# A change to a kernel

A Trainium2 kernel in raw Bass. Each change is traced through the code before it is run; then its result is given, and at the end why.

## The inputs

From the reference program:

~~~python
kernel_name = 'mk_conv_seq_d4_conv_nhwc768_r2_ee526c'
~~~

The reference program's inputs, by name, type and shape:

~~~text
x: float32 [2, 64, 64, 384]
L0_conv_w1: float32 [2, 8, 48, 48]
L0_conv_b1: float32 [2, 8, 48]
L0_conv_w2: float32 [2, 8, 48, 48]
L0_conv_b2: float32 [2, 8, 48]
L1_conv_ln1_g: float32 [384]
L1_conv_ln1_b: float32 [384]
L1_conv_ln2_g: float32 [384]
L1_conv_ln2_b: float32 [384]
L1_conv_w1: float32 [2, 8, 48, 48]
L1_conv_b1: float32 [2, 8, 48]
L1_conv_w2: float32 [2, 8, 48, 48]
L1_conv_b2: float32 [2, 8, 48]
L1_conv_mlp_w1: float32 [384, 1536]
L1_conv_mlp_b1: float32 [1536]
L1_conv_mlp_w2: float32 [1536, 384]
L1_conv_mlp_b2: float32 [384]
L2_conv_w1r: float32 [48, 48]
L2_conv_w1i: float32 [48, 48]
L2_conv_b1: float32 [48, 2]
L2_conv_w2r: float32 [48, 48]
L2_conv_w2i: float32 [48, 48]
L2_conv_b2: float32 [48, 2]
L3_conv_w1: float32 [8, 48, 48, 2]
L3_conv_b1: float32 [8, 48, 2]
L3_conv_w2: float32 [8, 48, 48, 2]
L3_conv_b2: float32 [8, 48, 2]
~~~

## The kernel

This version passes the check below. Parts that the changes do not touch are left out, as marked.

~~~python
from contextlib import ExitStack
import concourse.bass as bass
from concourse import mybir
ALU = mybir.AluOpType
ACT = mybir.ActivationFunctionType
F32 = mybir.dt.float32
F32R = mybir.dt.float32r
P = 128
BATCH, SIDE, CHANNELS = 2, 64, 384
BLOCKS, BLOCK = 8, 48
PAIR = 2 * BLOCK
PAIRS = CHANNELS // PAIR
HALF = SIDE // 2
HIDDEN = 4 * CHANNELS
KC, HC = CHANNELS // P, HIDDEN // P
TOKENS = 4 * P
TILES = BATCH * SIDE * SIDE // TOKENS
LAG = 2
WPART = 2 * CHANNELS
WPARTS = KC * HIDDEN // WPART
LAMBDA = 0.01
ONE_ROW = SIDE + BLOCK
ONE_GELU = 8.0
LN_EPS = 1e-5
LAYERS = 4
SPAN = BATCH * HALF
CHAN = 8
CHUNKS = BLOCK // CHAN
TWINS = CHUNKS // 2
PIECES = ((0, 0), (0, 1), (1, 1), (1, 0))
ROWCHUNK = 8
ROWCHUNKS = SIDE // ROWCHUNK
PARTS = 4
PART_ROWS = SIDE // PARTS
COLS = 8
RING = CHUNKS
AHEAD = 3
STATS = PAIRS + 1
SIGNS = 5
# ... lines 40 to 42 left out
ROWS = ONE_ROW + 1
MIX = SIDE + BLOCK
SECOND, BIAS = ROWS, ROWS + PAIR
W_COLS = BIAS + 1
MINUS = ROWS
READY_SECOND = MINUS + BLOCK
READY_BIAS = READY_SECOND + PAIR
W_ALL = READY_BIAS + 1
W_STEPS = 6
class Layer:
    def __init__(self, index, kh, forward, inverse, act, shrink, norm):
        self.index, self.kh, self.forward, self.inverse = index, kh, forward, inverse
        self.act, self.shrink, self.norm = act, shrink, norm
        self.full = kh == SIDE
        self.spread = 2 * BATCH if self.full else BATCH
        self.first_rows = 1 if self.full else 0
        sizes = [6, 8, 8, 8, 8, 8, 8, 6, 6] if self.full else [16] * 4
        starts = [sum(sizes[:n]) for n in range(len(sizes))]
        self.groups = list(zip(starts, sizes))
        self.n = len(sizes)
# ... lines 63 to 65 left out
    def column(self, slot):
        if slot >= SPAN:
            return slot - SPAN, C_D2B
        return slot, C_D2A if slot < BATCH else C_D2
LAYER = [Layer(0, SIDE, 1.0, 1.0 / SIDE, ACT.Relu, True, False),
         Layer(1, HALF, 1.0 / SIDE, 1.0, ACT.Gelu, False, True),
         Layer(2, SIDE, 1.0 / SIDE, 1.0, ACT.Relu, True, False),
         Layer(3, SIDE, 1.0 / SIDE, 1.0, ACT.Relu, True, False)]
SEGMENTS = [(0, BLOCKS), (BLOCKS, 2 * BLOCKS), (2 * BLOCKS, 4 * BLOCKS)]
UNITS = LAYERS * PAIRS
def layer_of(g):
    return LAYER[g // BLOCKS]
def groups_before(g):
    return sum(LAYER[n // BLOCKS].n for n in range(g))
def spread_before(g):
    return sum(LAYER[n // BLOCKS].n * LAYER[n // BLOCKS].spread for n in range(g))
def shrunk_before(g):
    return sum(LAYER[n // BLOCKS].n for n in range(g) if LAYER[n // BLOCKS].shrink)
def buffer_of(unit):
    return unit % 3 if unit < 2 * PAIRS else (unit - 2 * PAIRS) % 3
def uses_before(unit):
    return sum(buffer_of(n) == buffer_of(unit) for n in range(unit))
def rows_at(g, t):
    if not layer_of(g).full:
        return [(g - 2, 2 * t), (g - 2, 2 * t + 1)]
    if t == layer_of(g).n - 1:
        return [(g - 1, 0)]
    return [(g - 2, t + 1)] if t < ROWCHUNKS - 1 else []
def leads(g):
    return any(g == first for first, _ in SEGMENTS)
def z_before(g, k=0):
    return sum(TWINS * (2 if leads(n) else 4) for n in range(g)) + k * (2 if leads(g) else 4)
def z_shared_before(g, k=0):
    return sum(2 * TWINS for n in range(g) if leads(n)) + (2 * k if leads(g) else 0)
def at_slot(order, t):
    return [k for k, slot in enumerate(order) if slot == t]
def iterate(engine, count, body):
    body(0, False)
    with engine.Fori(1, count - 1) as i:
        body(i, False)
    body(count - 1, True)
def first_of(i):
    return isinstance(i, int) and i == 0
def wait_past(engine, semaphore, value):
    if not isinstance(value, int) or value > 0:
        engine.wait_ge(semaphore, value)
def build(nc, x, consts, spectral, lncols, ln1, cols, w1, w2, b2, out):
    with ExitStack() as ctx:
        def sb(name, shape):
            return ctx.enter_context(nc.sbuf_tensor(name, shape, F32))
        def sbr(name, shape):
            return ctx.enter_context(nc.sbuf_tensor(name, shape, F32R))
        def sem(name):
            return ctx.enter_context(nc.semaphore(name))
        after = [nc.dram_tensor(f"after_{n}", (BATCH, SIDE * SIDE, CHANNELS), F32).ap() for n in range(4)]
# ... lines 121 to 137 left out
        with ExitStack() as scope:
            def sb(name, shape, dtype=F32):
                return scope.enter_context(nc.sbuf_tensor(name, shape, dtype))
            xs.extend([sb("xs1", [P, SIDE, PAIR]), sb("xs2", [P, SIDE, PAIR])])
            with nc.sbuf_tensor("wraw", [P, WPART], F32) as wraw:
# ... lines 143 to 149 left out
            clamp = sb("clamp", [P, COLS * BLOCK])
# ... lines 151 to 153 left out
        with ExitStack() as scope:
            def sb(name, shape, dtype=F32):
                return scope.enter_context(nc.sbuf_tensor(name, shape, dtype))
# ... lines 157 to 159 left out
            with nc.sbuf_tensor("w1raw", [P, KC * HIDDEN], F32) as w1raw:
# ... lines 161 to 163 left out
            g = sb("g", [P, 2, TOKENS])
            sb("rest", [P, SIDE * PAIR - KC * HIDDEN - CHANNELS - 2 * TOKENS])
            xm = sb("xm", [P, 2, 4, CHANNELS])
            mt = sb("mt", [P, KC, TOKENS])
            sb("rest2", [P, SIDE * STATS * 6 + RING * CHAN * SIDE - 2 * 4 * CHANNELS - KC * TOKENS])
            with nc.sbuf_tensor("w2raw", [P, KC * HIDDEN], F32) as w2raw:
                pass
            w2l = sb("w2l", [P, KC * HIDDEN], F32R)
            w2h = sb("w2h", [P, KC * HIDDEN], F32R)
            gl = sb("gl", [P, 4, TOKENS], F32R)
            xh = sb("xh", [P, 2, 4, CHANNELS])
            mth[0] = sb("mth0", [P, KC, TOKENS], F32R)
            mtl[0] = sb("mtl0", [P, KC, TOKENS], F32R)
            gh = sb("gh", [P, 4, TOKENS], F32R)
        ps = ctx.enter_context(nc.psum_tensor("ps", [P, 8, 512], F32))
        F1_BANKS, F6_BANKS = (0, 1), (6, 7)
        F2_BANK, M1_BANK, M2_BANK, F5_BANK = 2, 3, 4, 5
        LAST_BANKS = (F5_BANK, M1_BANK)
        LEAD_BANKS = (F1_BANKS, F6_BANKS, F1_BANKS)
        TURN_BANKS, MM1_BANKS, MM2_BANKS = (6, 7), (4, 5), (0, 1, 2, 3)
        s_first, s_second, s_const, s_wts = sem("s_first"), sem("s_second"), sem("s_const"), sem("s_wts")
        x_loaded = [sem(f"x_loaded{n}") for n in range(3)]
        stored = [sem(f"stored{n}") for n in range(3)]
        x_first = sem("x_first")
        w_loaded, w_ready = [sem("w_loaded0"), sem("w_loaded1")], sem("w_ready")
        f1_done, f2_done, m1_done, m2_done = sem("f1_done"), sem("f2_done"), sem("m1_done"), sem("m2_done")
        f5_done, f6_done = sem("f5_done"), sem("f6_done")
        z_ready, zf_ready, h_ready = sem("z_ready"), sem("zf_ready"), sem("h_ready")
        clamped, u_ready, v_ready = sem("clamped"), sem("u_ready"), sem("v_ready")
        res_ready, gap_clear, u_clear = sem("res_ready"), sem("gap_clear"), sem("u_clear")
        u_imag, z_shared = sem("u_imag"), sem("z_shared")
        centred, xn_ready, rows_ready, sum_ready = sem("centred"), sem("xn_ready"), sem("rows_ready"), sem("sum_ready")
        gained, zf_part, u_part, col_ready = sem("gained"), sem("zf_part"), sem("u_part"), sem("col_ready")
# ... lines 197 to 209 left out
        def basis(col, width=P):
            return const[:, col:col + width]
        ident = basis(C_ID)
        LOADS = 16 * BATCH * PARTS
        TURN_AT = 8
        def image(a, b, first, rows, unit):
            i = unit % PAIRS
            return a[b].rearrange("(h w) c -> w h c", w=SIDE)[:, first:first + rows, i * PAIR:(i + 1) * PAIR]
        def residual(g, first, rows):
            n = g % 2
            return xs[buffer_of(g // 2)][:, first:first + rows, n * BLOCK:(n + 1) * BLOCK]
        def spectrum_piece(g, k, j, a, banks):
            first = 2 * k * CHAN + j
            to = z[a * SIDE:(a + 1) * SIDE, g % 2, :, first:first + 2 * CHAN - 1:2]
            data = ps[j * SIDE:(j + 1) * SIDE, banks[0]:banks[1] + 1, :]
            return (to.rearrange("p (k b) c -> p k b c", b=BATCH),
                    data.rearrange("p b (c a k) -> p a k b c", a=2, k=HALF)[:, a])
        def channels(g, k):
            first = g % 2 * BLOCK + k * CHAN
            return xs[buffer_of(g // 2)][:, :, first:first + CHAN].rearrange("p h c -> p c h")
        def tile_view(a, b, n):
            return a[b].rearrange("(n j w) c -> w n j c", w=SIDE, j=4)[:, bass.ds(n, 1)].rearrange("w o j c -> w (o j) c")
        block = ctx.enter_context(nc.Block())
        @block.sync
        def _(sp):
            def load_weights(unit):
                layer, i = unit // PAIRS, unit % PAIRS
                if unit >= 2:
                    sp.wait_ge(w_ready, W_STEPS * (unit - 1))
                sp.dma_start(wstage[:, unit % 2, :, :],
                             spectral[layer].rearrange("(g k) p n -> p g k n", k=2)[:, i]
                             ).then_inc(w_loaded[unit % 2], 16)
            def load_rows(unit, b, part, rows=PART_ROWS):
                first = part * PART_ROWS
                sp.dma_start(xs[buffer_of(unit)][b * SIDE:(b + 1) * SIDE, first:first + rows, :],
                             image(layer_in[unit // PAIRS], b, first, rows, unit)
                             ).then_inc(x_loaded[buffer_of(unit)], 16)
            def load_tile(r, n):
                for b in range(BATCH):
                    sp.dma_start(xm[b * SIDE:(b + 1) * SIDE, r], tile_view(after[1], b, n)).then_inc(m_loaded[r], 16)
            def load_unit(unit):
                for part in range(PARTS):
                    for b in range(BATCH):
                        load_rows(unit, b, part)
            def store_unit(unit):
                for part in range(PARTS):
                    sp.wait_ge(res_ready, ROWCHUNKS * (2 * unit + 1) + PART_ROWS // ROWCHUNK * (part + 1))
                    for b in range(BATCH):
                        sp.dma_start(image(layer_out[unit // PAIRS], b, part * PART_ROWS, PART_ROWS, unit),
# ... lines 259 to 264 left out
            def wait_stored(unit):
                sp.wait_ge(stored[buffer_of(unit)], LOADS * (uses_before(unit) + 1))
            def split_loads():
                for m in range(WPARTS):
                    if m:
                        sp.wait_ge(wpart_high, m)
                    sp.dma_start(wraw[:, :], w1[m // 2 * P:(m // 2 + 1) * P, m % 2 * WPART:(m % 2 + 1) * WPART]
                                 ).then_inc(wpart_loaded, 16)
            def units(first, last):
                load_weights(first + 2)
                for unit in range(first, last):
                    if unit == 2 * PAIRS - 1:
                        for n in range(PAIRS, 2 * PAIRS - 1):
                            wait_stored(n)
                        for b in range(BATCH):
                            sp.dma_start(xm[b * SIDE:(b + 1) * SIDE, 0, :, 0:CHANNELS - PAIR],
                                         tile_view(after[1], b, 0)[:, :, 0:CHANNELS - PAIR]).then_inc(m_loaded[0], 16)
                        sp.wait_ge(f2_done, groups_before(2 * BLOCKS))
                        sp.dma_start(w2raw[:, :].rearrange("p (k n) -> p k n", k=HC),
                                     w2.rearrange("(k p) n -> p k n", p=P)).then_inc(w2_loaded, 16)
# ... lines 285 to 342 left out
        def _(pe):
            def f1(g, k):
                L = layer_of(g)
                chunk = CHUNKS * g + 2 * k + 1
                if L.norm and g == BLOCKS:
                    pe.wait_ge(rows_ready, SIDE)
                elif L.norm:
                    pe.wait_ge(xn_ready, chunk - CHUNKS * (BLOCKS + 1) + 1)
                else:
                    pe.wait_ge(xt_ready, chunk + 1 - (CHUNKS * BLOCKS if L.index > 1 else 0))
                free = z_before(g, k - 1 if leads(g) and k == TWINS - 1 else k)
                shared = z_shared_before(g, k - 1 if k == TWINS - 1 else 0)
                if free:
                    pe.wait_ge(z_ready, free)
                if shared:
                    pe.wait_ge(z_shared, shared)
                banks = LEAD_BANKS[k] if leads(g) else F1_BANKS
                if leads(g) and g and k == 1:
                    pe.wait_ge(res_ready, ROWCHUNKS * g)
                for c in range(CHAN):
                    slot, first = (chunk - 1 + c // (CHAN // 2)) % RING, c % (CHAN // 2) * 2
                    for b in range(BATCH):
                        rows = slice(b * SIDE, (b + 1) * SIDE)
                        for j in range(2):
                            mm = pe.matmul(ps[j * SIDE:(j + 1) * SIDE, banks[b], c * SPAN:(c + 1) * SPAN],
                                           xn[rows, slot, first + j, :], const[rows, C_D1:C_D1 + SPAN],
                                           start=True, stop=True)
                mm.then_inc(f1_done, 1)
            def f2(g, t):
                L = layer_of(g)
                if t == 0:
                    pe.wait_ge(z_ready, z_before(g + 1))
                    if leads(g):
                        pe.wait_ge(z_shared, z_shared_before(g + 1))
                    if g == 0:
                        pe.wait_ge(s_second, 16)
                        pe.wait_ge(gap_clear, 1)
                start, size = L.groups[t]
                for n in range(size):
                    slot, col = L.column(start + n)
                    for a in range(2):
                        mm = pe.matmul(ps[a * SIDE:a * SIDE + BLOCK, F2_BANK, n * L.kh:(n + 1) * L.kh],
                                       z[:, g % 2, slot, :], basis(col + a * SIDE, L.kh), start=True, stop=True)
                mm.then_inc(f2_done, 1)
            def m1(g, t):
                L = layer_of(g)
                unit = g // 2
                if t == 0 and g % 2 == 0:
                    pe.wait_ge(w_ready, W_STEPS * (unit + 1))
                n = groups_before(g) + t
                pe.wait_ge(zf_ready, n + 1)
                width = L.groups[t][1] * L.kh
                for rows in (slice(0, SIDE), slice(SIDE, ROWS)):
                    mm = pe.matmul(ps[rows, M1_BANK, 0:width], w[unit % 2][0:MIX, g % 2, rows],
                                   zf[0:MIX, n % 2, 0:width], start=True, stop=True)
                mm.then_inc(m1_done, 1)
            def m2(g, t):
                L = layer_of(g)
                n = groups_before(g) + t
                pe.wait_ge(h_ready, n + 1)
                if n >= 1:
                    pe.wait_ge(u_ready, spread_before(g) + L.spread * t)
                mix = w[g // 2 % 2]
                start, size = L.groups[t]
                if L.full:
                    for c in range(size):
                        p, b = c // BATCH, c % BATCH
                        col = READY_SECOND if start + c < SPAN else MINUS
                        mm = pe.matmul(ps[b * SIDE:(b + 1) * SIDE, M2_BANK, p * PAIR:(p + 1) * PAIR],
                                       h[0:ROWS, n % 2, c * SIDE:(c + 1) * SIDE],
                                       mix[0:ROWS, g % 2, col:col + PAIR], start=True, stop=True)
                    mm.then_inc(m2_done, 1)
                    return
                before = (g - BLOCKS) * L.n + t
                if before:
                    pe.wait_ge(u_imag, BATCH * before)
                for q in range(size // BATCH):
                    for a in range(2):
                        col = READY_SECOND + a * BLOCK
                        mm = pe.matmul(ps[a * SIDE:(a + 1) * SIDE, M2_BANK, q * BLOCK:(q + 1) * BLOCK],
                                       h[0:ROWS, n % 2, q * SIDE:(q + 1) * SIDE],
                                       mix[0:ROWS, g % 2, col:col + BLOCK], start=True, stop=True)
                mm.then_inc(m2_done, 1)
            def f5(g, k, bank=F5_BANK, reuse=1):
                L = layer_of(g)
                n = CHUNKS * g + k
                if k == 0:
                    if g == 0:
                        pe.wait_ge(s_const, 16)
                    pe.wait_ge(u_ready, spread_before(g + 1))
                    if L.norm:
                        pe.wait_ge(u_imag, BATCH * L.n * (g - BLOCKS + 1))
                    if L.norm and g % BLOCKS < 2:
                        pe.wait_ge(u_clear, 2)
                if n >= reuse:
                    pe.wait_ge(v_ready, n + 1 - reuse)
                for c in range(CHAN):
                    for a in range(2):
                        mm = pe.matmul(ps[a * SIDE:(a + 1) * SIDE, bank, c * SIDE:(c + 1) * SIDE],
                                       u[:, g % 2, k * CHAN + c, BATCH * a:BATCH * a + SPAN],
                                       basis((C_D5 if L.full else C_D5H) + a * SIDE, SIDE),
                                       start=True, stop=True)
                mm.then_inc(f5_done, 1)
            def f6(g, k):
                n = ROWCHUNKS * g + k
                if k == 0:
                    pe.wait_ge(v_ready, CHUNKS * (g + 1))
                if n >= 2:
                    pe.wait_ge(res_ready, n - 1)
                rows = slice(k * ROWCHUNK, (k + 1) * ROWCHUNK)
                for a in range(2):
                    mm = pe.matmul(ps[a * SIDE:(a + 1) * SIDE, F6_BANKS[n % 2], 0:ROWCHUNK * BLOCK],
                                   basis(C_D6 + a * SIDE, SIDE), v[:, g % 2, rows, :].rearrange("p h c -> p (h c)"),
                                   start=True, stop=True)
                mm.then_inc(f6_done, 1)
            def spectral(first, last):
                for k in range(TWINS):
                    f1(first, k)
                for g in range(first, last):
                    L = layer_of(g)
                    for t in range(L.n):
                        if t:
                            m1(g, t - 1)
                        elif g > first:
                            m1(g - 1, layer_of(g - 1).n - 1)
                        rows = [r for r in rows_at(g, t) if r[0] >= first]
                        ahead = at_slot(L.f1_at, t) if g + 1 < last else []
                        behind = at_slot(L.f5_at, t) if g > first else []
                        for r in rows[0:1]:
                            f6(*r)
                        f2(g, t)
                        for k in ahead[0:1]:
                            f1(g + 1, k)
                        for k in behind[0:1]:
                            f5(g - 1, k)
                        for r in rows[1:]:
                            f6(*r)
                        for k in ahead[1:]:
                            f1(g + 1, k)
                        for k in behind[1:]:
                            f5(g - 1, k)
                        if t:
                            m2(g, t - 1)
                        elif g > first:
                            m2(g - 1, layer_of(g - 1).n - 1)
                g = last - 1
                m1(g, layer_of(g).n - 1)
                for k in range(L.first_rows, 4):
                    f6(g - 1, k)
                m2(g, layer_of(g).n - 1)
                f6(g - 1, 4)
                for k in range(CHUNKS):
                    if k < 3:
                        f6(g - 1, 5 + k)
                    f5(g, k, LAST_BANKS[k % 2], 2)
                for k in range(ROWCHUNKS):
                    f6(g, k)
            def turn(r, i, k):
                if k == 0:
                    pe.wait_ge(xh_ready, 4 * (r + 1) + i * 8)
                if k >= 2:
                    pe.wait_ge(mt_ready, KC * r + k - 1 + i * (2 * KC))
                for j in range(4):
                    mm = pe.transpose(ps[:, TURN_BANKS[k % 2], j * P:(j + 1) * P],
                                      xh[:, r, j, k * P:(k + 1) * P], ident)
                mm.then_inc(turned, 1)
            def token_mlp():
                def first(r, i, n):
# ... lines 511 to 516 left out
                    for k in range(KC):
                        at = slice(k * HIDDEN + n * P, k * HIDDEN + (n + 1) * P)
                        for m, (a, b) in enumerate([(w1h, mth), (w1h, mtl), (w1l, mth)]):
                            mm = pe.matmul(ps[:, MM1_BANKS[n % 2], :], a[:, at], b[r][:, k, :],
                                           start=k == 0 and m == 0, stop=k == KC - 1 and m == 2)
                    mm.then_inc(mm1_done, 1)
                def second(r, i, n):
                    pe.wait_ge(g_low, HC * r + n + 1 + i * (2 * HC))
# ... lines 525 to 529 left out
                    for j in range(4):
# ... lines 531 to 534 left out
                        if n == HC - 1:
                            mm.then_inc(mm2_done, 1)
                def tile(r, i, following):
                    for t in range(HC + LAG):
                        if t < HC:
                            first(r, i, t)
                        if 0 <= t - TURN_AT < KC and following:
                            turn(*following, t - TURN_AT)
                        if t >= LAG:
                            second(r, i, t - LAG)
                def body(i, last):
                    tile(0, i, (1, i))
                    tile(1, i, None if last else (0, i + 1))
# ... lines 548 to 557 left out
        def _(act):
            def f1(g, k, pieces):
                act.wait_ge(f1_done, TWINS * g + k + 1)
                banks = LEAD_BANKS[k] if leads(g) else F1_BANKS
                for j, a in pieces:
                    to, data = spectrum_piece(g, k, j, a, banks)
                    act.activation(to, data, ACT.Copy, scale=layer_of(g).forward).then_inc(z_ready, 1)
            def normalise_row(r):
                if r == 0:
                    act.wait_ge(f1_done, TWINS * BLOCKS)
                    act.wait_ge(x_loaded[buffer_of(PAIRS)], LOADS * (uses_before(PAIRS) + 1))
                if r % ROWCHUNK == 0:
                    act.wait_ge(rstd_ready, r // ROWCHUNK + 1)
                act.activation(xn[:, :, :, r], xs[buffer_of(PAIRS)][:, r, 0:BLOCK].rearrange("p (k c) -> p k c", c=CHAN),
                               ACT.Identity, scale=rstd[:, r:r + 1], bias=shift[:, r:r + 1]).then_inc(rows_ready, 1)
            def f2(g, t):
                L = layer_of(g)
                n = groups_before(g) + t
                act.wait_ge(f2_done, n + 1)
                width = L.groups[t][1] * L.kh
                to, data = zf[0:MIX, n % 2, 0:width], ps[0:MIX, F2_BANK, 0:width]
                if not L.norm:
                    act.activation(to, data, ACT.Copy).then_inc(zf_ready, 1)
                    return
                block = g - BLOCKS
                if g == BLOCKS and t == 0:
                    act.wait_ge(s_wts, 48)
                    act.wait_ge(col_ready, 1)
                done = act.activation(to, data, ACT.Identity, scale=lncol[0:MIX, 0, block:block + 1])
                if t:
                    done.then_inc(zf_ready, 1)
                else:
                    done.then_inc(zf_part, 1)
                    act.wait_ge(zf_part, block + 1)
                    step = slice(0, BATCH * L.kh, L.kh)
                    act.activation(zf[0:BLOCK, n % 2, step], ps[0:BLOCK, F2_BANK, step], ACT.Identity,
                                   scale=lncol[0:BLOCK, 0, block:block + 1],
                                   bias=lncol[0:BLOCK, 1, block:block + 1]).then_inc(zf_ready, 1)
            def m1(g, t):
                L = layer_of(g)
                n = groups_before(g) + t
                act.wait_ge(m1_done, n + 1)
                width = L.groups[t][1] * L.kh
                act.activation(h[0:ROWS, n % 2, 0:width], ps[0:ROWS, M1_BANK, 0:width],
                               L.act, bias=w[g // 2 % 2][0:ROWS, g % 2, READY_BIAS:W_ALL]).then_inc(h_ready, 1)
            def m2(g, t):
                L = layer_of(g)
                act.wait_ge(m2_done, groups_before(g) + t + 1)
                start, size = L.groups[t]
                for b in range(BATCH):
                    part = slice(SIDE + b * HALF, SIDE + (b + 1) * HALF)
                    act.activation(u[HALF:SIDE, g % 2, :, start + b:start + size:BATCH],
                                   ps[part, M2_BANK, 0:size // BATCH * BLOCK].rearrange("p (s c) -> p c s", c=BLOCK),
                                   ACT.Copy).then_inc(u_imag, 1)
            def f5(g, k, bank=F5_BANK):
                act.wait_ge(f5_done, CHUNKS * g + k + 1)
                if k == 0 and g >= 2:
                    act.wait_ge(f6_done, ROWCHUNKS * (g - 1))
                act.activation(v[:, g % 2, :, k * CHAN:(k + 1) * CHAN],
                               ps[:, bank, :].rearrange("p (c h) -> p h c", h=SIDE), ACT.Copy,
                               scale=layer_of(g).inverse).then_inc(v_ready, 1)
            def split(m):
                act.wait_ge(wpart_loaded, 16 * (m + 1))
                act.activation(w1h[:, m * WPART:(m + 1) * WPART], wraw[:, :], ACT.Copy).then_inc(wpart_high, 1)
            def spectral(first, last):
                if LAYER[first // BLOCKS].norm:
                    for r in range(SIDE):
                        normalise_row(r)
                for k in range(TWINS):
                    f1(first, k, PIECES[0:2])
                for g in range(first, last):
                    L = layer_of(g)
                    for t in range(L.n):
                        late = at_slot(L.f1_at, t - 1) if g + 1 < last else []
                        ahead = at_slot(L.f1_at, t) if g + 1 < last else []
                        behind = at_slot(L.f5_at, t) if g > first else []
                        for k in late:
                            f1(g + 1, k, PIECES[2:3])
                        if t:
                            m1(g, t - 1)
                        elif g > first:
                            m1(g - 1, layer_of(g - 1).n - 1)
                        for k in late:
                            f1(g + 1, k, PIECES[3:4])
                        f2(g, t)
                        for k in ahead:
                            f1(g + 1, k, PIECES[0:2])
                        for k in behind:
                            f5(g - 1, k)
                        if L.norm and t:
                            m2(g, t - 1)
                        elif L.norm and g > first:
                            m2(g - 1, L.n - 1)
                        if g == 1 and 1 <= t <= WPARTS:
                            split(t - 1)
                g = last - 1
                m1(g, layer_of(g).n - 1)
                if layer_of(g).norm:
                    m2(g, layer_of(g).n - 1)
                for k in range(CHUNKS):
                    f5(g, k, LAST_BANKS[k % 2])
            def turn(r, i, k):
                if r == 0 and k == 0 and first_of(i):
                    act.wait_ge(s_wts, 48)
                act.wait_ge(turned, KC * r + k + 1 + i * (2 * KC))
                act.activation(mt[:, k, :], ps[:, TURN_BANKS[k % 2], :], ACT.Identity,
                               scale=colp[:, HC + k:HC + k + 1],
                               bias=colp[:, HC + KC + k:HC + KC + k + 1]).then_inc(mt_ready, 1)
            def token_mlp():
                def first(r, i, n):
                    act.wait_ge(mm1_done, HC * r + n + 1 + i * (2 * HC))
                    wait_past(act, g_low, HC * r + n - 1 + i * (2 * HC))
                    act.activation(g[:, n % 2, :], ps[:, MM1_BANKS[n % 2], :], ACT.Gelu,
                                   bias=colp[:, n:n + 1]).then_inc(g_ready, 1)
                    act.wait_ge(g_ready, HC * r + n + 1 + i * (2 * HC))
                    act.activation(gh[:, n % 4, :], g[:, n % 2, :], ACT.Copy).then_inc(g_high, 1)
                def tile(r, i, following):
                    for t in range(HC):
                        first(r, i, t)
                        if 0 <= t - TURN_AT < KC and following:
                            turn(*following, t - TURN_AT)
                def body(i, last):
                    tile(0, i, (1, i))
                    tile(1, i, None if last else (0, i + 1))
                def split_second(n):
                    at = slice(n * CHANNELS, (n + 1) * CHANNELS)
                    act.activation(w2h[:, at], w2raw[:, at], ACT.Copy).then_inc(w2_high, 1)
                act.wait_ge(res_ready, ROWCHUNKS * (2 * BLOCKS - 1) + 1)
                act.activation(xm[:, 0, :, CHANNELS - PAIR:], xs[buffer_of(2 * PAIRS - 1)][:, 0:4, :],
                               ACT.Copy).then_inc(head_copied, 1)
                act.wait_ge(w2_loaded, 16)
# ... lines 689 to 695 left out
                act.wait_ge(om_ready, 4 * TILES)
                act.activation(xs[buffer_of(2 * PAIRS)][:, SIDE - 4:, :], om[:, 1, :, 0:PAIR],
                               ACT.Copy).then_inc(tail_copied, 1)
            spectral(*SEGMENTS[0])
            spectral(*SEGMENTS[1])
            token_mlp()
            spectral(*SEGMENTS[2])
        @block.vector
        def _(dve):
            def f1(g, k):
                dve.wait_ge(f1_done, TWINS * g + k + 1)
                for j, a in PIECES[2:4]:
                    to, data = spectrum_piece(g, k, j, a, LEAD_BANKS[k])
                    dve.tensor_scalar(to, data, layer_of(g).forward, None, ALU.mult).then_inc(z_shared, 1)
            def m2(g, t):
                L = layer_of(g)
                dve.wait_ge(m2_done, groups_before(g) + t + 1)
                start, size = L.groups[t]
                if L.full:
                    pairs = size // BATCH
                    part, data = clamp[:, 0:pairs * PAIR], ps[:, M2_BANK, 0:pairs * PAIR]
                    dve.tensor_scalar(part, data, LAMBDA, -LAMBDA, ALU.min, ALU.max).then_inc(clamped, 1)
                    dve.wait_ge(clamped, shrunk_before(g) + t + 1)
                    for b, a in ((0, 0), (0, 1), (1, 1), (1, 0)):
                        mine, to = slice(b * SIDE, (b + 1) * SIDE), slice(a * SIDE, (a + 1) * SIDE)
                        whole, limited = (d[mine].rearrange("p (s a c) -> p a c s", a=2, c=BLOCK)[:, a]
                                          for d in (data, part))
                        dve.tensor_tensor(u[to, g % 2, :, start + b:start + size:BATCH], whole, limited,
                                          ALU.subtract).then_inc(u_ready, 1)
                    return
                for b in range(BATCH):
                    data = ps[b * HALF:(b + 1) * HALF, M2_BANK, 0:size // BATCH * BLOCK]
                    dve.tensor_copy(u[0:HALF, g % 2, :, start + b:start + size:BATCH],
                                    data.rearrange("p (s c) -> p c s", c=BLOCK)).then_inc(u_ready if t else u_part, 1)
                if t == 0:
                    block = g - BLOCKS
                    if block == 0:
                        dve.wait_ge(s_wts, 48)
                    dve.wait_ge(u_part, BATCH * (block + 1))
                    mean = u[0:1, g % 2, :, 0:BATCH]
                    offset = lnrow[0:1, 1, block * BLOCK:(block + 1) * BLOCK].unsqueeze(2).to_broadcast([1, BLOCK, BATCH])
                    dve.scalar_tensor_tensor(mean, offset, float(SIDE), mean, ALU.mult, ALU.add).then_inc(u_ready, BATCH)
            def f6(g, k):
                n = ROWCHUNKS * g + k
                L = layer_of(g)
                if L.norm and k == 0:
                    dve.wait_ge(sum_ready, CHUNKS * (g - BLOCKS + 1))
                dve.wait_ge(f6_done, n + 1)
                to = residual(g, k * ROWCHUNK, ROWCHUNK)
                dve.tensor_tensor(to, ps[:, F6_BANKS[n % 2], 0:ROWCHUNK * BLOCK].rearrange("p (h c) -> p h c", c=BLOCK),
                                  to, ALU.add).then_inc(res_ready, 1)
                last = g >= BLOCKS - 2
                if L.index == 0 and (g % 2 or last):
                    dve.wait_ge(res_ready, n + 1)
                    if g == 1 and k == 0:
                        dve.wait_ge(wpart_high, WPARTS)
                    for r in range(k * ROWCHUNK, (k + 1) * ROWCHUNK):
                        data = xs[buffer_of(g // 2)][:, r, :]
                        if last:
                            data = data[:, g % 2 * BLOCK:(g % 2 + 1) * BLOCK]
                        dve.bn_stats(st[:, r, g - PAIRS + 1 if last else g // 2, :], data).then_inc(st_done, 1)
                    if g == BLOCKS - 1:
                        dve.wait_ge(st_done, (STATS - 1) * SIDE + (k + 1) * ROWCHUNK)
                        for r in range(k * ROWCHUNK, (k + 1) * ROWCHUNK):
                            dve.bn_aggr(mv[:, r, :], st[:, r].rearrange("p a b -> p (a b)")).then_inc(mv_ready, 1)
            def centre(n):
                g, k = BLOCKS + n // CHUNKS, n % CHUNKS
                unit = g // 2
                if n == CHUNKS:
                    dve.wait_ge(mv_ready, SIDE)
                    dve.wait_ge(rstd_ready, ROWCHUNKS)
                    dve.wait_ge(x_loaded[buffer_of(unit)], LOADS * (uses_before(unit) + 1))
                if k == 0 and g % 2 == 0:
                    dve.wait_ge(x_loaded[buffer_of(unit)], LOADS * (uses_before(unit) + 1))
                dve.wait_ge(sum_ready, n - RING + 1)
                to = xn[:, n % RING]
                mean = mv[:, :, 0].unsqueeze(1).to_broadcast([P, CHAN, SIDE])
                dve.tensor_tensor(to, channels(g, k), mean, ALU.subtract).then_inc(centred, 1)
                dve.wait_ge(centred, n - CHUNKS + 1)
                dve.tensor_tensor(to, to, rstd[:, :].unsqueeze(1).to_broadcast([P, CHAN, SIDE]),
                                  ALU.mult).then_inc(xn_ready, 1)
            def split_first(n):
                if n == 0:
                    dve.wait_ge(w1_loaded, 16)
                    dve.wait_ge(wpart_high, WPARTS)
                low, raw, high = (a[:, :].rearrange("p (k n) -> p k n", k=KC)[:, :, n * P:(n + 1) * P]
                                  for a in (w1l, w1raw, w1h))
                dve.tensor_tensor(low, raw, high, ALU.subtract).then_inc(w1_low, 1)
            def spectral(first, last):
                norm = LAYER[first // BLOCKS].norm
                if norm:
                    for n in range(CHUNKS, CHUNKS + AHEAD):
                        centre(n)
                for k in range(TWINS):
                    f1(first, k)
                for g in range(first, last):
                    L = layer_of(g)
                    for t in range(L.n):
                        rows = [r for r in rows_at(g, t) if r[0] >= first]
                        ahead = [CHUNKS * (g + 1 - first) + k + AHEAD for k in at_slot(L.centre_at, t)] if norm else []
                        ahead = [n for n in ahead if n < CHUNKS * (last - first)]
                        for r in rows[0:1]:
                            f6(*r)
                        for n in ahead[0:1]:
                            centre(n)
                        for r in rows[1:]:
                            f6(*r)
                        for n in ahead[1:]:
                            centre(n)
                        if t:
                            m2(g, t - 1)
                        elif g > first:
                            m2(g - 1, layer_of(g - 1).n - 1)
                        if norm:
                            n = 2 * (L.n * (g - last + 2) + t) - L.n
                            if 0 <= n < HC:
                                split_first(n)
                                split_first(n + 1)
                g = last - 1
                for k in range(L.first_rows, 4):
                    f6(g - 1, k)
                m2(g, layer_of(g).n - 1)
                for k in range(4, ROWCHUNKS):
                    f6(g - 1, k)
                for k in range(ROWCHUNKS):
                    f6(g, k)
                    if norm and k == 2:
                        dve.wait_ge(head_copied, 1)
                        statistics(0, 0)
                if norm:
                    normalise(0, 0)
            def statistics(r, i):
                dve.wait_ge(m_loaded[r], 16 * BATCH + i * (16 * BATCH))
                for j in range(4):
                    dve.bn_stats(stat[:, j, :], xm[:, r, j, :]).then_inc(st2_done, 1)
                dve.wait_ge(st2_done, 4 * (r + 1) + i * 8)
                dve.tensor_copy(counts[:, :], stat[:, :, 0])
                for j in range(4):
                    dve.bn_aggr(mv2[:, r, j, :], stat[:, j, :]).then_inc(mv2_ready, 1)
            def normalise(r, i):
                dve.wait_ge(mv2_ready, 4 * (r + 1) + i * 8)
                dve.wait_ge(rstd2_ready, r + 1 + i * 2)
                for j in range(4):
                    dve.tensor_scalar(xh[:, r, j, :], xm[:, r, j, :], mv2[:, r, j, 0:1], rstd2[:, r, j:j + 1],
                                      ALU.subtract, ALU.mult).then_inc(xh_ready, 1)
            def split_input(r, i, k):
                if r == 1 and k == 0 and first_of(i):
                    dve.wait_ge(stored[buffer_of(2 * PAIRS - 1)], LOADS * (uses_before(2 * PAIRS - 1) + 1))
                dve.wait_ge(mt_ready, KC * r + k + 1 + i * (2 * KC))
                dve.tensor_copy(mth[r][:, k, :], mt[:, k, :]).then_inc(mt_high, 1)
                dve.wait_ge(mt_high, KC * r + k + 1 + i * (2 * KC))
                dve.tensor_tensor(mtl[r][:, k, :], mt[:, k, :], mth[r][:, k, :],
                                  ALU.subtract).then_inc(mt_low, 1)
            def split_second(n):
                dve.wait_ge(w2_high, n + 1)
                at = slice(n * CHANNELS, (n + 1) * CHANNELS)
                dve.tensor_tensor(w2l[:, at], w2raw[:, at], w2h[:, at], ALU.subtract).then_inc(w2_low, 1)
            def token_mlp():
                def split_hidden(r, i, n):
                    dve.wait_ge(g_high, HC * r + n + 1 + i * (2 * HC))
                    dve.tensor_tensor(gl[:, n % 4, :], g[:, n % 2, :], gh[:, n % 4, :],
                                      ALU.subtract).then_inc(g_low, 1)
                def results(r, i):
                    dve.wait_ge(skip_ready, r + 1 + i * 2)
                    wait_past(dve, m_stored[r], i * (16 * BATCH))
                    for j in range(4):
                        dve.wait_ge(mm2_done, 4 * r + j + 1 + i * 8)
                        dve.tensor_tensor(om[:, r, j, :], ps[:, MM2_BANKS[j], 0:CHANNELS], xm[:, r, j, :],
                                          ALU.add).then_inc(om_ready, 1)
# ... lines 865 to 877 left out
                def body(i, last):
                    tile(0, i, (1, i))
                    tile(1, i, None if last else (0, i + 1))
                for k in range(KC):
                    split_input(0, 0, k)
                iterate(dve, TILES // 2, body)
            dve.memset(ps[HALF:SIDE, F2_BANK, :], 0.0).then_inc(gap_clear, 1)
            spectral(*SEGMENTS[0])
            spectral(*SEGMENTS[1])
            token_mlp()
            dve.wait_ge(om_ready, 4 * TILES)
            dve.memset(ps[HALF:SIDE, F2_BANK, :], 0.0).then_inc(gap_clear, 1)
            spectral(*SEGMENTS[2])
        @block.gpsimd
        def _(pool):
            pool.memset(power[:, :], -0.5).then_inc(rs_step, 1)
            pool.memset(eps[:, :], LN_EPS).then_inc(rs_step, 1)
            def weights(unit):
                gelu = LAYER[unit // PAIRS].act == ACT.Gelu
                pool.wait_ge(w_loaded[unit % 2], 16 * (unit // 2 + 1))
                if unit >= 2:
                    pool.wait_ge(m2_done, groups_before(2 * unit - 2))
                n = unit % 2
                imag = SECOND + BLOCK
                src, to = wstage[0:MIX, n], w[n][0:MIX]
                one, row = wstage[0:ROWS, n], w[n][0:ROWS]
                minus = const[0:MIX, C_SIGN:C_SIGN + 1].unsqueeze(1).to_broadcast([MIX, 2, SIDE])
                pool.tensor_tensor(to[:, :, 0:SIDE], src[:, :, 0:SIDE], minus, ALU.mult).then_inc(w_ready, 1)
                pool.tensor_copy(to[:, :, SIDE:ROWS], src[:, :, SIDE:ROWS]).then_inc(w_ready, 1)
                real = C_SIGN + (2 if gelu else 1)
                ready_imag = READY_SECOND + BLOCK
# ... lines 909 to 931 left out
            def keep(n):
                g, k = BLOCKS + n // CHUNKS, n % CHUNKS
                data, channel = channels(g, k), n * CHAN
                pool.wait_ge(f1_done, TWINS * BLOCKS + n // 2 + 1)
                scale = lnrow[:, 0, channel:channel + CHAN].unsqueeze(2).to_broadcast([P, CHAN, SIDE])
                pool.tensor_tensor(xn[:, n % RING], xn[:, n % RING], scale, ALU.mult).then_inc(gained, 1)
                pool.wait_ge(gained, n + 1)
                pool.tensor_tensor(data, data, xn[:, n % RING], ALU.add).then_inc(sum_ready, 1)
            def root(k):
                at = slice(k * ROWCHUNK, (k + 1) * ROWCHUNK)
                pool.wait_ge(mv_ready, (k + 1) * ROWCHUNK)
                pool.tensor_tensor(rstd[:, at], mv[:, at, 1], eps[:, :].to_broadcast([P, ROWCHUNK]), ALU.add).then_inc(rs_step, 1)
                pool.tensor_scalar(shift[:, at], mv[:, at, 0], -1.0, None, ALU.mult).then_inc(rs_step, 1)
                pool.wait_ge(rs_step, 4 + 3 * k)
                pool.tensor_tensor(rstd[:, at], rstd[:, at], power[:, :].to_broadcast([P, ROWCHUNK]), ALU.pow).then_inc(rs_step, 1)
                pool.wait_ge(rs_step, 5 + 3 * k)
                pool.tensor_tensor(shift[:, at], shift[:, at], rstd[:, at], ALU.mult).then_inc(rstd_ready, 1)
# ... lines 949 to 961 left out
            def spectral(first, last):
                for g in range(first, last):
                    for k in range(CHUNKS):
                        if layer_of(g).norm:
                            keep(CHUNKS * (g - first) + k)
                        else:
                            turn(g, k)
                    if g % 2 and g > first + 1 and g + 1 < 4 * BLOCKS:
                        weights((g + 1) // 2)
                    if g == 0:
                        pool.wait_ge(s_second, 16)
                        weights(0)
                    if g == 1:
                        weights(1)
# ... lines 976 to 989 left out
def host_constants():
# ... lines 991 to 995 left out
    d1 = np.tile(col.reshape(SIDE, SPAN), (BATCH, 1))
# ... lines 997 to 1018 left out
        for to in range(2):
# ... lines 1020 to 1025 left out
def ln_columns(g, b):
    import numpy as np
    t = np.zeros((P, 2, BLOCKS), np.float32)
    for row in range(2):
        t[row * SIDE:row * SIDE + BLOCK, 0] = g.reshape(BLOCKS, BLOCK).T
    t[0:BLOCK, 1] = b.reshape(BLOCKS, BLOCK).T
    return t
def kernel(**inputs):
# ... lines 1034 to 1037 left out
    def all_blocks(t):
        return np.broadcast_to(t, (BLOCKS,) + t.shape)
# ... lines 1040 to 1062 left out
    args = [nc.dram_tensor(k, t.shape, mybir.dt.from_np(t.dtype), kind="ExternalInput").ap() for k, t in arrays.items()]
    out = nc.dram_tensor("out", (BATCH, SIDE * SIDE, CHANNELS), F32, kind="ExternalOutput").ap()
# ... lines 1065 to 1068 left out
~~~

## The check

Each version is built for the chip and then run in the instruction-level simulator with its race detector on. The run must end, and the outputs must be finite and agree with the reference within bounds. A version can fail by a data race, a semaphore race, a deadlock, NaN or inf, wrong values, a read of memory that it has not written, or a refusal by the build. The simulator fills memory that was never written with NaN and refuses most reads of bytes that still belong to an earlier tile.

## Change 1, to the kernel above

~~~diff
--- before.py
+++ after.py
@@ -77,8 +77,21 @@
     return LAYER[g // BLOCKS]
 def groups_before(g):
     return sum(LAYER[n // BLOCKS].n for n in range(g))
-def spread_before(g):
-    return sum(LAYER[n // BLOCKS].n * LAYER[n // BLOCKS].spread for n in range(g))
+GROUPS = [(g, t) for g in range(LAYERS * BLOCKS) for t in range(LAYER[g // BLOCKS].n)]
+def spread_of(count):
+    return sum(layer_of(g).spread for g, _ in GROUPS[:count])
+def imag_of(count):
+    return sum(BATCH for g, _ in GROUPS[:count] if layer_of(g).norm)
+def drains(g, k):
+    last = [b for _, b in SEGMENTS if g < b][0]
+    return g == last - 1 or g == last - 2 and k >= layer_of(g).first_rows
+ROW_CHUNKS = [(g, k) for g in range(LAYERS * BLOCKS) for k in range(ROWCHUNKS)]
+def row_bank(g, k):
+    return 1 if drains(g, k) and k % 2 else 0
+def rows_to_clear(g, k):
+    n = ROWCHUNKS * g + k
+    earlier = [m for m in range(n) if row_bank(*ROW_CHUNKS[m]) == row_bank(g, k)]
+    return earlier[-1] + 1 if earlier else 0
 def shrunk_before(g):
     return sum(LAYER[n // BLOCKS].n for n in range(g) if LAYER[n // BLOCKS].shrink)
 def buffer_of(unit):
@@ -176,10 +189,10 @@
             mtl[0] = sb("mtl0", [P, KC, TOKENS], F32R)
             gh = sb("gh", [P, 4, TOKENS], F32R)
         ps = ctx.enter_context(nc.psum_tensor("ps", [P, 8, 512], F32))
-        F1_BANKS, F6_BANKS = (0, 1), (6, 7)
-        F2_BANK, M1_BANK, M2_BANK, F5_BANK = 2, 3, 4, 5
+        F1_BANKS, M2_BANKS, F6_BANKS = (0, 1), (4, 7), (6, 0)
+        F2_BANK, M1_BANK, F5_BANK = 2, 3, 5
         LAST_BANKS = (F5_BANK, M1_BANK)
-        LEAD_BANKS = (F1_BANKS, F6_BANKS, F1_BANKS)
+        LEAD_BANKS = (F1_BANKS, (6, 7), F1_BANKS)
         TURN_BANKS, MM1_BANKS, MM2_BANKS = (6, 7), (4, 5), (0, 1, 2, 3)
         s_first, s_second, s_const, s_wts = sem("s_first"), sem("s_second"), sem("s_const"), sem("s_wts")
         x_loaded = [sem(f"x_loaded{n}") for n in range(3)]
@@ -400,26 +413,26 @@
                 L = layer_of(g)
                 n = groups_before(g) + t
                 pe.wait_ge(h_ready, n + 1)
-                if n >= 1:
-                    pe.wait_ge(u_ready, spread_before(g) + L.spread * t)
+                if n >= 2:
+                    pe.wait_ge(u_ready, spread_of(n - 1))
+                bank = M2_BANKS[n % 2]
                 mix = w[g // 2 % 2]
                 start, size = L.groups[t]
                 if L.full:
                     for c in range(size):
                         p, b = c // BATCH, c % BATCH
                         col = READY_SECOND if start + c < SPAN else MINUS
-                        mm = pe.matmul(ps[b * SIDE:(b + 1) * SIDE, M2_BANK, p * PAIR:(p + 1) * PAIR],
+                        mm = pe.matmul(ps[b * SIDE:(b + 1) * SIDE, bank, p * PAIR:(p + 1) * PAIR],
                                        h[0:ROWS, n % 2, c * SIDE:(c + 1) * SIDE],
                                        mix[0:ROWS, g % 2, col:col + PAIR], start=True, stop=True)
                     mm.then_inc(m2_done, 1)
                     return
-                before = (g - BLOCKS) * L.n + t
-                if before:
-                    pe.wait_ge(u_imag, BATCH * before)
+                if imag_of(n - 1):
+                    pe.wait_ge(u_imag, imag_of(n - 1))
                 for q in range(size // BATCH):
                     for a in range(2):
                         col = READY_SECOND + a * BLOCK
-                        mm = pe.matmul(ps[a * SIDE:(a + 1) * SIDE, M2_BANK, q * BLOCK:(q + 1) * BLOCK],
+                        mm = pe.matmul(ps[a * SIDE:(a + 1) * SIDE, bank, q * BLOCK:(q + 1) * BLOCK],
                                        h[0:ROWS, n % 2, q * SIDE:(q + 1) * SIDE],
                                        mix[0:ROWS, g % 2, col:col + BLOCK], start=True, stop=True)
                 mm.then_inc(m2_done, 1)
@@ -429,9 +442,9 @@
                 if k == 0:
                     if g == 0:
                         pe.wait_ge(s_const, 16)
-                    pe.wait_ge(u_ready, spread_before(g + 1))
+                    pe.wait_ge(u_ready, spread_of(groups_before(g + 1)))
                     if L.norm:
-                        pe.wait_ge(u_imag, BATCH * L.n * (g - BLOCKS + 1))
+                        pe.wait_ge(u_imag, imag_of(groups_before(g + 1)))
                     if L.norm and g % BLOCKS < 2:
                         pe.wait_ge(u_clear, 2)
                 if n >= reuse:
@@ -447,11 +460,12 @@
                 n = ROWCHUNKS * g + k
                 if k == 0:
                     pe.wait_ge(v_ready, CHUNKS * (g + 1))
-                if n >= 2:
-                    pe.wait_ge(res_ready, n - 1)
+                clear = rows_to_clear(g, k)
+                if clear:
+                    pe.wait_ge(res_ready, clear)
                 rows = slice(k * ROWCHUNK, (k + 1) * ROWCHUNK)
                 for a in range(2):
-                    mm = pe.matmul(ps[a * SIDE:(a + 1) * SIDE, F6_BANKS[n % 2], 0:ROWCHUNK * BLOCK],
+                    mm = pe.matmul(ps[a * SIDE:(a + 1) * SIDE, F6_BANKS[row_bank(g, k)], 0:ROWCHUNK * BLOCK],
                                    basis(C_D6 + a * SIDE, SIDE), v[:, g % 2, rows, :].rearrange("p h c -> p (h c)"),
                                    start=True, stop=True)
                 mm.then_inc(f6_done, 1)
@@ -603,11 +617,12 @@
             def m2(g, t):
                 L = layer_of(g)
                 act.wait_ge(m2_done, groups_before(g) + t + 1)
+                bank = M2_BANKS[(groups_before(g) + t) % 2]
                 start, size = L.groups[t]
                 for b in range(BATCH):
                     part = slice(SIDE + b * HALF, SIDE + (b + 1) * HALF)
                     act.activation(u[HALF:SIDE, g % 2, :, start + b:start + size:BATCH],
-                                   ps[part, M2_BANK, 0:size // BATCH * BLOCK].rearrange("p (s c) -> p c s", c=BLOCK),
+                                   ps[part, bank, 0:size // BATCH * BLOCK].rearrange("p (s c) -> p c s", c=BLOCK),
                                    ACT.Copy).then_inc(u_imag, 1)
             def f5(g, k, bank=F5_BANK):
                 act.wait_ge(f5_done, CHUNKS * g + k + 1)
@@ -637,9 +652,9 @@
                             m1(g, t - 1)
                         elif g > first:
                             m1(g - 1, layer_of(g - 1).n - 1)
+                        f2(g, t)
                         for k in late:
                             f1(g + 1, k, PIECES[3:4])
-                        f2(g, t)
                         for k in ahead:
                             f1(g + 1, k, PIECES[0:2])
                         for k in behind:
@@ -710,10 +725,13 @@
             def m2(g, t):
                 L = layer_of(g)
                 dve.wait_ge(m2_done, groups_before(g) + t + 1)
+                bank = M2_BANKS[(groups_before(g) + t) % 2]
                 start, size = L.groups[t]
                 if L.full:
                     pairs = size // BATCH
-                    part, data = clamp[:, 0:pairs * PAIR], ps[:, M2_BANK, 0:pairs * PAIR]
+                    part, data = clamp[:, 0:pairs * PAIR], ps[:, bank, 0:pairs * PAIR]
+                    if groups_before(g) + t:
+                        dve.wait_ge(u_ready, spread_of(groups_before(g) + t))
                     dve.tensor_scalar(part, data, LAMBDA, -LAMBDA, ALU.min, ALU.max).then_inc(clamped, 1)
                     dve.wait_ge(clamped, shrunk_before(g) + t + 1)
                     for b, a in ((0, 0), (0, 1), (1, 1), (1, 0)):
@@ -724,7 +742,7 @@
                                           ALU.subtract).then_inc(u_ready, 1)
                     return
                 for b in range(BATCH):
-                    data = ps[b * HALF:(b + 1) * HALF, M2_BANK, 0:size // BATCH * BLOCK]
+                    data = ps[b * HALF:(b + 1) * HALF, bank, 0:size // BATCH * BLOCK]
                     dve.tensor_copy(u[0:HALF, g % 2, :, start + b:start + size:BATCH],
                                     data.rearrange("p (s c) -> p c s", c=BLOCK)).then_inc(u_ready if t else u_part, 1)
                 if t == 0:
@@ -742,7 +760,7 @@
                     dve.wait_ge(sum_ready, CHUNKS * (g - BLOCKS + 1))
                 dve.wait_ge(f6_done, n + 1)
                 to = residual(g, k * ROWCHUNK, ROWCHUNK)
-                dve.tensor_tensor(to, ps[:, F6_BANKS[n % 2], 0:ROWCHUNK * BLOCK].rearrange("p (h c) -> p h c", c=BLOCK),
+                dve.tensor_tensor(to, ps[:, F6_BANKS[row_bank(g, k)], 0:ROWCHUNK * BLOCK].rearrange("p (h c) -> p h c", c=BLOCK),
                                   to, ALU.add).then_inc(res_ready, 1)
                 last = g >= BLOCKS - 2
                 if L.index == 0 and (g % 2 or last):
@@ -783,11 +801,11 @@
                 dve.tensor_tensor(low, raw, high, ALU.subtract).then_inc(w1_low, 1)
             def spectral(first, last):
                 norm = LAYER[first // BLOCKS].norm
+                for k in range(TWINS):
+                    f1(first, k)
                 if norm:
                     for n in range(CHUNKS, CHUNKS + AHEAD):
                         centre(n)
-                for k in range(TWINS):
-                    f1(first, k)
                 for g in range(first, last):
                     L = layer_of(g)
                     for t in range(L.n):
~~~

### Trace

**1. The diff, hunk by hunk.**
- Helpers: `spread_before` goes. `GROUPS`, `spread_of`, `imag_of`, `drains`, `row_bank` and `rows_to_clear` arrive.
- Banks: M2 goes from 4 to (4, 7), F6 from (6, 7) to (6, 0), and the lead pair (6, 7) is spelled out.
- PE `m2`: bank `n % 2`, with `u_ready` and `u_imag` waits one group looser.
- PE `f5`: its waits are renamed.
- PE `f6`: bank by `row_bank`, wait by `rows_to_clear`.
- ACT `m2`: bank. ACT `spectral`: `PIECES[3:4]` moves behind `f2`.
- DVE `m2`: bank and a new `u_ready` wait before `clamp`. DVE `f6`: bank. DVE `spectral`: lead `f1` moves before `centre`.

**2. Counts.** A full layer has n = 9 and spread 4; the norm layer has n = 4 and spread 2. `groups_before(8)` = 72 and `groups_before(16)` = 104. `spread_of(72)` = 288 and `spread_of(104)` = 352, the same as the old sums. `imag_of(groups_before(g+1))` for g = 8 is 2*4 = 8, equal to the old `BATCH * L.n * 1`. The `f5` waits are unchanged in value.

**3. Is M2 bank reuse ordered?** Group n writes the bank of group n-2.
- n = 0 uses bank 4 and n = 1 uses bank 7, with no wait. n = 2 waits for `spread_of(1)` = 4, which is all of group 0. n = 103 waits for `spread_of(102)`, groups 0 to 101.
- In the norm layer ACT reads too. n = 73 needs `imag_of(72)` = 0, since n = 71 was a full group. n = 74 needs `imag_of(73)` = 2, which is group 72. At t = 0 DVE raises `u_ready` only after its `u_part` wait, so both copies have finished.
- Full group 104 after norm group 102 needs ACT's reads finished; `f5(15, 0)` already waited for all of `u_imag`. Bank reuse is covered.

**4. Does the looser wait expose `clamp` or `h`?** `clamp` is a single buffer, and DVE can now receive `m2_done` for n before its own subtractions of n-1 end. The new `dve.wait_ge(u_ready, spread_of(groups_before(g) + t))` closes that. ACT writes `h[n % 2]` after `m1_done` n+1, and PE issues `m1(n)` behind `m2(n-1)`. The Trainium skill's TensorE page states that matmuls complete in program order, so `m2(n-2)` has read `h`. M1's bank 3 is freed by `h_ready` before `m2`.

**5. Bank 7 against its other users.** `f1(lead, 1)` writes banks 6 and 7. `f2(lead, 0)` waits for `z_ready` and `z_shared` in full before any `m2` of that segment. Conversely `f1(8, 1)` follows `m2(7, 8)`, n = 71, bank 7: `f5(7, 0)` waited for `spread_of(72)`. In the token part `turn` with k = 1 writes bank 7, and m2's n = 103 was drained by the waits of `f5(15, 0)`. This holds.

**6. F6 banks.** Outside the drain every row chunk uses bank 6. `f6(0, 0)` has no wait and `f6(0, 1)` waits for `res_ready` 1.
- In the drain, (6, 1) uses bank 0 with no earlier row there. (6, 2) uses bank 6 after (6, 0), n = 48, and waits for 49. (6, 3) waits for 50.
- (14, 1) waits for (7, 7), 64. (14, 0) follows (13, 7) and waits for 112.
- (8, 0) follows (7, 6) and waits for 63.
- The same `row_bank(g, k)` stands in the DVE reader.

**7. Can a drain row hit a live f1 in bank 0?** In full layers `rows_at` puts (last-2, 0) at slot 8 of last-1, and k >= 1 is issued after the loop. In the norm layer all of last-2 comes after the loop. `drains` matches `first_rows` = 1 and 0. All `f1(last-1)` were drained before, by `pe.wait_ge(z_ready, z_before(g + 1))` in `f2(last-1, 0)`. No overlap.

**8. Next segment's f1 in bank 0.** `f1(8, 0)` lacks the `res_ready` wait that only k = 1 has, while (7, 7) was read from bank 0. Is it unordered? It waits for `rows_ready` 64. ACT's row 56 waits for `rstd_ready` 8, Pool's `root(7)` waits for `mv_ready` 64, and DVE raises that only after `dve.wait_ge(res_ready, n + 1)` with n = 63. The chain orders it.

**9. Token part in bank 0.** `second` writes MM2 bank 0 after (15, 7). The start of `token_mlp` and part of `second` are left out. The transposed operand needs `turn(0, ...)`, which waits for `xh_ready` 4. DVE raises that in `normalise(0, 0)`, queued behind `f6(15, 7)`, and the skill's PSUM page calls the VectorE queue strict FIFO. At g = 16 bank 0 last held token results, whose handover is unchanged.

**10. Does the tighter f6 wait make a cycle?** Full layers have one row per slot. PE's f6 at slot t waits for DVE's row of an earlier slot, behind which, apart from the one wait for `wpart_high` in `f6(1, 0)`, stands at most an `m2` that PE already issued. The norm layer has two.
- PE `f6(r1)` now needs DVE `f6(r0)` of the same slot, behind `centre` and `m2(t-2)` of slot t-1. PE issued `m2(t-2)` in slot t-1.
- `centre(n)` with n = 6(g-7)+k+3 waits for keeps up to n-6. For k < 3 those belong to block g, whose f1 is past. For k = 3 and 4 they need `f1(g+1, 0)`, for k = 5 `f1(g+1, 1)`.
- `f1_at` and `centre_at` are left out. ACT's `late` at t-1 means every f1 slot is at most 2, so the three twins fall in slots 0 to 2. A cycle would need a centre placed a slot ahead of its f1. No printed line shows that.

**11. Segment end.** PE order is rows first_rows..3, `m2`, row 4, then 5..7 mixed with f5. DVE order is rows up to 3, `m2`, then 4..7. PE's waits are always on rows earlier in both lists.

**12. ACT reorder.** `f1(g+1, k)` of slot t on PE waits for the fourth late piece. ACT now waits for `f2_done` first, but PE issues `f2(g, t)` before the f1 calls of that slot. What precedes `f2` on PE is `m1(t-1)`, needing an earlier ACT f2 and at the start of a unit Pool's `w_ready`, and `f6`, needing DVE and at k = 0 the `v_ready` of ACT's earlier f5. Neither needs the piece. Counts of `z_ready` are the same.

**13. DVE lead f1 before centre, g = 8.** `f1(8, 0)` on DVE waits for `f1_done` 25. PE needs `rows_ready`, whose DVE contributions ended in segment 0. PE `f1(8, 2)` needs DVE's two pieces of k = 0, now earlier than before. PE `f1(8, 1)` needs ACT's pieces and `res_ready` 64. None needs `centre(6..8)`, and those wait for keeps fed by these same f1. No cycle; `mv` waits inside `centre(6)` remain.

**14. Legality and concurrent reads.** No matmul exceeds one bank. In the norm m2, DVE reads partitions 0-63 and ACT 64-127, which are different quadrants of one bank. No new memory is allocated.

**15. Weighing.** The riskiest new access is `f1(8, 0)` over bank 0 after drain row (7, 7), closed by the `rows_ready`, `rstd_ready`, `mv_ready`, `res_ready` chain. What is left is the hidden slot tables in step 10. The forecast is that the version passes.

Verdict before the run: it passes the check (chance of passing: 87 in 100).

### Result

The version passed the check. It also gave the right result on a Trainium2 chip.

## Why change 1 passed

A near version failed with a data race:

~~~text
RaceCondition: Single-core race (core 0)
WRITE(clamp) without proper synchronization with prior op READ(clamp) which is DVE instruction #9, but this WRITE is only synchronized with DVE instructions through #8.
Prior Instruction I-20197 : DVE TensorTensor wait:S[clamped]>=1 out=[dt.float32@u_set:[[6336, 64], [66, 48], [2, 3]]] in=[dt.float32@ps_set+2048:[[4096, 64], [1, 48], [96, 3]], dt.float32@clamp_set:[[384, 64], [1, 48], [96, 3]]] op=AluOpType.subtract  update:S[u_ready]++1
[cut]
~~~

From that version to this one:

~~~diff
--- before.py
+++ after.py
@@ -731,4 +731,6 @@
                     pairs = size // BATCH
                     part, data = clamp[:, 0:pairs * PAIR], ps[:, bank, 0:pairs * PAIR]
+                    if groups_before(g) + t:
+                        dve.wait_ge(u_ready, spread_of(groups_before(g) + t))
                     dve.tensor_scalar(part, data, LAMBDA, -LAMBDA, ALU.min, ALU.max).then_inc(clamped, 1)
                     dve.wait_ge(clamped, shrunk_before(g) + t + 1)
~~~

The easiest place to break is `clamp`, which stays a single buffer while M2 gains two banks. Before the change, PE's `pe.wait_ge(u_ready, spread_before(g) + L.spread * t)` protected it. Group n's `m2_done` could not rise until all subtractions of the earlier groups had finished, and DVE waits for `m2_done` before clamping. Now PE waits only from `n >= 2`, for `spread_of(n - 1)`, so `m2_done` says nothing about group n-1's readers.

The added `dve.wait_ge(u_ready, spread_of(groups_before(g) + t))` restores the order; for group 1 it asks for 4.

Without that line the near version failed with `WRITE(clamp)` against a READ by DVE #9. The printed instruction waits for `clamped>=1` and reads `ps_set+2048`, which is bank 4, so it is group 0's first subtraction. The memset, six lead `f1` pieces and the clamp make eight DVE instructions before it, matching "only synchronized with DVE instructions through #8". The writer is not named; it is likely group 1's `tensor_scalar`. The deciding rule comes from the message: DVE queue order alone does not order an overwrite after a read for the checker.

The bank moves hold too: PE's looser waits still cover group n-2, and `rows_to_clear` covers the previous row chunk in the same bank.

The trace in hindsight. The forecast was right. Step 4 decided it: it saw that `m2_done` can arrive before the subtractions of n-1 end and named the added wait, and the near version's run confirms this. 

Recounted: `spread_of(72)` = 288, `spread_of(104)` = 352, `imag_of(73)` = 2, `(14, 1)` waits for 64, `(8, 0)` for 63.

Step 8's chain into bank 0 holds in printed lines, except that the calls of `root` are left out. Step 10 rested on the left-out `f1_at` and `centre_at`, and step 9 partly on left-out `second` and `token_mlp` lines; the pass settles both for the simulator. The chip run gave the right result, without proving every order. Step 15 ranked bank 0 as riskiest; the near run shows a real fault at `clamp` once its wait is missing, and no run shown here tests bank 0 without its chain.

To carry over. When a PSUM result is double-buffered and the producer's wait is loosened by one group, check every single-buffered scratch that the old wait also protected, here `clamp`. Look for a wait on its last readers before the next write, even when reader and writer are on the same engine.
